# A change to a kernel

A Trainium2 kernel in Tile for eight cores. Each change is traced through the code before it is run; then its result is given, and at the end why.

## The inputs

From the reference program:

~~~python
kernel_name = 'mk_cond_seq_d1_seqx_r4_3995c1'
~~~

The reference program's inputs, by name, type and shape, before any split over the cores:

~~~text
x: bfloat16 [8, 512, 256]
cond_2048: bfloat16 [8, 512]
mask_BxS_ff1: bfloat16 [8, 512]
L0_cond_norm_w: bfloat16 [256]
L0_cond_norm_b: bfloat16 [256]
L0_cond_q_w: bfloat16 [256, 256]
L0_cond_q_b: bfloat16 [256]
L0_cond_k_w: bfloat16 [256, 256]
L0_cond_k_b: bfloat16 [256]
L0_cond_v_w: bfloat16 [256, 256]
L0_cond_v_b: bfloat16 [256]
L0_cond_emb_w: bfloat16 [512, 512]
L0_cond_emb_b: bfloat16 [512]
L0_cond_sb_norm_w: bfloat16 [256]
L0_cond_sb_norm_b: bfloat16 [256]
L0_cond_out_w: bfloat16 [256, 256]
L0_cond_out_b: bfloat16 [256]
~~~

## The kernel

This version passes the check below.

~~~python
from concourse import mybir
from concourse.libnrt import PhysicalAddress
from concourse.replica_groups import get_dma_mask_from_physical, logical_to_physical_core_id
BF = mybir.dt.bfloat16
F32 = mybir.dt.float32
AF = mybir.ActivationFunctionType
ALU = mybir.AluOpType
ET = mybir.EngineType
EPS = 1e-5
SHARD = ("core_a", "core_b", "hbm")
def input_shard_spec():
    return {
        "x": (SHARD, None, None),
        "cond_2048": (SHARD, None),
        "mask_BxS_ff1": (SHARD, None),
    }
def kernel(tc, ins, outs):
    nc = tc.nc
    out = outs[0]
    W = {k[len("L0_cond_"):]: v for k, v in ins.items() if k.startswith("L0_cond_")}
    x_d, cond_d, mask_d = ins["x"], ins["cond_2048"], ins["mask_BxS_ff1"]
    NB, G = 4, 2
    CH = [(0, 128, 0, 0), (128, 128, 1, 0), (256, 128, 2, 0), (384, 64, 3, 0), (448, 64, 3, 64)]
    with (
        tc.sbuf_pool(name="const", bufs=1) as cp,
        tc.sbuf_pool(name="work", bufs=2) as wp,
        tc.sbuf_pool(name="pp", bufs=6) as ppool,
        tc.psum_pool(name="sc", bufs=2) as scp,
        tc.psum_pool(name="mm", bufs=2) as mmp,
        tc.psum_pool(name="ya", bufs=2) as yap,
        tc.manual_schedule(engines={ET.PE, ET.Activation, ET.DVE, ET.Pool, ET.SP}),
    ):
        recv = [cp.tile([c[1], 8, 256], BF, name=f"recv{i}") for i, c in enumerate(CH)]
        x_sb = cp.tile([128, 4, 256], BF, name="x_sb")
        xr = x_d[0, :, :].rearrange("(p b) d -> b p d", b=4)
        wk = cp.tile([128, 2, 256], BF, name="wk")
        wq = cp.tile([128, 2, 256], BF, name="wq")
        wv = cp.tile([128, 2, 256], BF, name="wv")
        wo = cp.tile([128, 2, 256], BF, name="wo")
        we = cp.tile([128, 4, 512], BF, name="we")
        def wload(eng, t, src):
            eng.dma_start(out=t[:], in_=src.rearrange("(t p) o -> p t o", p=128))
        def col(eng, name, src, n):
            t = cp.tile([128, n], BF, name=name)
            eng.dma_start(out=t[:], in_=src.rearrange("(t p) -> p t", p=128))
            return t
        def xload(b):
            nc.sync.dma_start(out=x_sb[:, b, :], in_=xr[b])
        xload(0)
        wload(nc.scalar, wk, W["k_w"])
        nw = col(nc.sync, "nw", W["norm_w"][:], 2)
        wload(nc.scalar, wq, W["q_w"])
        xload(1)
        nb_ = col(nc.sync, "nb_", W["norm_b"][:], 2)
        xload(2)
        qb = col(nc.sync, "qb", W["q_b"][:], 2)
        xload(3)
        msk = cp.tile([128, 4], BF, name="msk")
        nc.sync.dma_start(out=msk[:], in_=mask_d[0, :].rearrange("(p b) -> p b", b=4))
        wload(nc.sync, wv, W["v_w"])
        vb = cp.tile([128, 256], BF, name="vb")
        nc.sync.dma_start(out=vb[:], in_=W["v_b"][None, :].to_broadcast([128, 256]))
        cnd = col(nc.sync, "cnd", cond_d[0, :], 4)
        wload(nc.sync, we, W["emb_w"])
        eb = col(nc.sync, "eb", W["emb_b"][:], 4)
        sw = col(nc.sync, "sw", W["sb_norm_w"][:], 2)
        sb = col(nc.sync, "sb", W["sb_norm_b"][:], 2)
        wload(nc.sync, wo, W["out_w"])
        ob = cp.tile([128, 256], BF, name="ob")
        nc.sync.dma_start(out=ob[:], in_=W["out_b"][None, :].to_broadcast([128, 256]))
        x_hi = cp.tile([64, 256], BF, name="x_hi")
        nc.sync.dma_start(out=x_hi[:], in_=xr[3, 64:128])
        ones = cp.tile([128, 128], BF, name="ones")
        nc.vector.memset(ones[:], 1.0)
        ident = cp.tile([128, 128], BF, name="ident")
        nc.gpsimd.affine_select(out=ident[:], in_=ones[:], pattern=[[1, 128]], compare_op=ALU.is_equal,
                                fill=0.0, base=0, channel_multiplier=-1)
        hm8 = cp.tile([128, 8], BF, name="hm8")
        nc.gpsimd.affine_select(out=hm8[:], in_=ones[:, 0:8], pattern=[[-16, 8]], compare_op=ALU.is_ge,
                                fill=0.0, base=0, channel_multiplier=1)
        nc.gpsimd.affine_select(out=hm8[:], in_=hm8[:], pattern=[[16, 8]], compare_op=ALU.is_ge,
                                fill=0.0, base=15, channel_multiplier=-1)
        hm = cp.tile([128, 8, 128], BF, name="hm")
        nc.scalar.activation(hm[:], hm8[:, :, None].to_broadcast([128, 8, 128]), AF.Copy)
        neghalf = cp.tile([128, 1], F32, name="neghalf")
        nc.gpsimd.memset(neghalf[:], -0.5)
        def f32cols(eng, name, src, n):
            t = cp.tile([128, n], F32, name=name)
            eng.tensor_copy(t[:], src[:])
            return t
        st = cp.tile([128, 4, 6], F32, name="st")
        mv = cp.tile([128, 4, 2], F32, name="mv")
        ve1 = cp.tile([128, 4], F32, name="ve1")
        rstd = cp.tile([128, 4], F32, name="rstd")
        z = cp.tile([128, 4, 256], BF, name="z")
        xnT = cp.tile([128, 2, 512], BF, name="xnT")
        kT = cp.tile([128, 2, 512], BF, name="kT")
        qT = cp.tile([128, 2, 512], BF, name="qT")
        qz = [cp.tile([128, 8, 512], BF, name=f"qz{g}") for g in range(G)]
        vx = cp.tile([128, 4, 16, 17], BF, name="vx")
        vbm = cp.tile([128, 4, 256], F32, name="vbm")
        xb = cp.tile([128, 4, 256], F32, name="xb")
        xbh = cp.tile([64, 256], F32, name="xbh")
        A = cp.tile([128, 2], F32, name="A")
        Bc = cp.tile([128, 2], F32, name="Bc")
        def stats(b):
            nc.vector.bn_stats(out=st[:, b, :], in_=x_sb[:, b, :])
            nc.vector.bn_aggr(out=mv[:, b, :], in_=st[:, b, :])
            nc.vector.tensor_scalar_add(ve1[:, b:b + 1], mv[:, b, 1:2], EPS)
            nc.gpsimd.tensor_tensor(rstd[:, b:b + 1], ve1[:, b:b + 1], neghalf[:], ALU.pow)
        def zed(b, eng):
            eng.tensor_scalar(z[:, b, :], x_sb[:, b, :], mv[:, b, 0:1], rstd[:, b:b + 1], ALU.subtract, ALU.mult)
        xT = {}
        def tr(b, pool, tag):
            xT[b] = pool.tile([128, 2, 128], BF, tag=tag, name="xT")
            for t in range(2):
                nc.tensor.transpose(xT[b][:, t, :], z[:, b, t * 128:(t + 1) * 128], ident[:])
        def evac_x(b, engs):
            for t in range(2):
                o, i = xnT[:, t, b * 128:(b + 1) * 128], xT[b][:, t, :]
                if engs[t] == "a":
                    nc.scalar.activation(o, i, AF.Identity, scale=nwf[:, t:t + 1], bias=nbf[:, t:t + 1])
                else:
                    nc.vector.tensor_scalar(o, i, nwf[:, t:t + 1], nbf[:, t:t + 1], ALU.mult, ALU.add)
        pj = {}
        def proj(w, b, key):
            ps = mmp.tile([128, 2, 128], F32, tag="mm", name="pj")
            for g in range(G):
                for t in range(2):
                    nc.tensor.matmul(ps[:, g, :], w[:, t, g * 128:(g + 1) * 128], xnT[:, t, b * 128:(b + 1) * 128],
                                     start=t == 0, stop=t == 1, skip_group_check=True)
            pj[key, b] = ps
        def evac_k(b, eng):
            o = kT[:, :, b * 128:(b + 1) * 128]
            if eng == "a":
                nc.scalar.copy(o, pj["k", b][:])
            else:
                nc.vector.tensor_copy(o, pj["k", b][:])
        def evac_q(b):
            nc.vector.tensor_tensor(qT[:, :, b * 128:(b + 1) * 128], pj["q", b][:],
                                    qbf[:, :, None].to_broadcast([128, 2, 128]), ALU.add)
        def expand(g, c, h0=0, h1=8):
            cs = slice(c * 128, (c + 1) * 128)
            nc.vector.tensor_mul(qz[g][:, h0:h1, cs], qT[:, g:g + 1, cs].to_broadcast([128, h1 - h0, 128]),
                                 hm[:, h0:h1, :])
        def vproj(b):
            ps = mmp.tile([128, 256], F32, tag="mm", name="pv")
            for t in range(2):
                nc.tensor.matmul(ps[:], xnT[:, t, b * 128:(b + 1) * 128], wv[:, t, :], start=t == 0, stop=t == 1)
            nc.vector.scalar_tensor_tensor(vx[:, b, :, 0:16], ps[:].rearrange("p (h l) -> p h l", l=16),
                                           mem[:, b:b + 1], vbm[:, b, :].rearrange("p (h l) -> p h l", l=16),
                                           ALU.mult, ALU.add)
        cs_ = {}
        def cond_silu():
            cf = cp.tile([128, 4], F32, name="cf")
            nc.vector.tensor_copy(cf[:], cnd[:])
            th = cp.tile([128, 4], F32, name="cth")
            nc.scalar.activation(th[:], cf[:], AF.Tanh, scale=0.5)
            sl = cp.tile([128, 4], F32, name="csl")
            nc.vector.scalar_tensor_tensor(sl[:], th[:], 1.0, cf[:], ALU.add, ALU.mult)
            slb = cp.tile([128, 4], BF, name="cslb")
            nc.vector.tensor_scalar_mul(slb[:], sl[:], 0.5)
            cs_["slb"] = slb
        def cond_mm(o):
            if o == 0:
                cs_["ps"] = mmp.tile([128, 4], F32, tag="mm", name="pe")
            for k in range(4):
                nc.tensor.matmul(cs_["ps"][:, o:o + 1], we[:, k, o * 128:(o + 1) * 128], cs_["slb"][:, k:k + 1],
                                 start=(o == 0 and k == 0), stop=(k == 3), skip_group_check=True)
        def cond_fin():
            ebf = f32cols(nc.vector, "ebf", eb, 4)
            e1 = cp.tile([128, 4], F32, name="e1")
            nc.vector.tensor_add(e1[:], cs_["ps"][:], ebf[:])
            swf, sbf = f32cols(nc.vector, "swf", sw, 2), f32cols(nc.vector, "sbf", sb, 2)
            nc.vector.scalar_tensor_tensor(A[:], e1[:, 0:2], 1.0, swf[:], ALU.add, ALU.mult)
            nc.vector.scalar_tensor_tensor(Bc[:], e1[:, 0:2], 1.0, sbf[:], ALU.add, ALU.mult)
            nc.vector.tensor_add(Bc[:], Bc[:], e1[:, 2:4])
        seq = [(0, g, range(8), [mb]) for mb in range(4) for g in range(2)]
        for c in (1, 2):
            seq += [(c, g, range(8), [mb]) for g in range(2) for mb in range(4)]
        seq += [(3, g, range(8), mbs) for g in range(2) for mbs in ([0, 1], [2, 3])]
        seq += [(4, g, range(h, h + 4), range(4)) for g in range(2) for h in (0, 4)]
        NT = len(seq)
        sc, P, ya = {}, {}, {}
        def qk(i):
            c, g, hs, mbs = seq[i]
            n0, n = CH[c][:2]
            s = scp.tile([128, 1024], F32, tag="s", name="s")
            w = len(hs) * n
            per = min(w, 512) // n
            o = 0
            for mb in mbs:
                for h in range(hs[0], hs[0] + len(hs), per):
                    nc.tensor.matmul(s[:, o:o + per * n], kT[:, g, mb * 128:(mb + 1) * 128],
                                     qz[g][:, h:h + per, n0:n0 + n], start=True, stop=True, skip_group_check=True)
                    o += per * n
            sc[i] = s
        def ex(i):
            P[i] = ppool.tile([128, 1024], BF, tag="p", name="p")
            nc.scalar.activation(P[i][:], sc.pop(i)[:], AF.Exp)
        started = set()
        def av(i):
            c, g, hs, mbs = seq[i]
            n = CH[c][1]
            p = P.pop(i)
            if c not in ya:
                ya[c] = yap.tile([n, 16, 17], F32, tag="y", name="y")
            o = 0
            for mb in mbs:
                for h in hs:
                    nc.tensor.matmul(ya[c][:, g * 8 + h, :], p[:, o:o + n], vx[:, mb, g * 8 + h, :],
                                     start=c not in started, stop=(mb == 3), skip_group_check=True)
                    started.add(c)
                    o += n
        E = {}
        def norm_begin(c):
            n = CH[c][1]
            E[c] = dict(rs=wp.tile([n, 16], F32, tag="rs", name="rs"),
                        yn=wp.tile([n, 16, 16], F32, tag="yn", name="yn"),
                        s2=wp.tile([n, 4, 6], F32, tag="s2", name="s2"))
        def norm(c, h0, h1, slot):
            e, y = E[c], ya[c]
            n = CH[c][1]
            nc.vector.reciprocal(e["rs"][:, h0:h1], y[:, h0:h1, 16])
            nc.vector.tensor_tensor(e["yn"][:, h0:h1, :], y[:, h0:h1, 0:16],
                                    e["rs"][:, h0:h1, None].to_broadcast([n, h1 - h0, 16]), ALU.mult)
            nc.vector.bn_stats(out=e["s2"][:, slot, :], in_=e["yn"][:, h0:h1, :].rearrange("p h l -> p (h l)"))
        def norm_end(c, slots):
            n = CH[c][1]
            e = E[c]
            m2 = wp.tile([n, 2], F32, tag="m2", name="m2")
            nc.vector.bn_aggr(out=m2[:], in_=e["s2"][:, 0:slots, :])
            v2 = wp.tile([n, 1], F32, tag="v2", name="v2")
            nc.vector.tensor_scalar_add(v2[:], m2[:, 1:2], EPS)
            r2 = wp.tile([n, 1], F32, tag="r2", name="r2")
            nc.gpsimd.tensor_tensor(r2[:], v2[:], neghalf[0:n, :], ALU.pow)
            e.update(m2=m2, r2=r2)
        def zz(c):
            n = CH[c][1]
            e = E[c]
            zb = wp.tile([n, 256], BF, tag="zb", name="zb")
            nc.vector.tensor_scalar(zb[:], e["yn"][:].rearrange("p h l -> p (h l)"), e["m2"][:, 0:1], e["r2"][:],
                                    ALU.subtract, ALU.mult)
            e["zb"] = zb
        def ztr(c):
            n = CH[c][1]
            e = E[c]
            zT = mmp.tile([128, 2, n], BF, tag="mm", name="zT")
            for t in range(2):
                nc.tensor.transpose(zT[:, t, :], e["zb"][:, t * 128:(t + 1) * 128], ident[0:n, 0:n])
            u = wp.tile([128, 2, n], F32, tag="u", name="u")
            for t in range(2):
                nc.vector.tensor_scalar(u[:, t, :], zT[:, t, :], A[:, t:t + 1], Bc[:, t:t + 1], ALU.mult, ALU.add)
            e["u"] = u
        def act(c):
            n = CH[c][1]
            e = E[c]
            th = wp.tile([128, 2, n], F32, tag="th", name="th")
            nc.scalar.activation(th[:], e["u"][:], AF.Tanh, scale=0.5)
            hT = wp.tile([128, 2, n], BF, tag="hT", name="hT")
            nc.vector.scalar_tensor_tensor(hT[:], th[:], 1.0, e["u"][:], ALU.add, ALU.mult)
            e["hT"] = hT
        orow = out.rearrange("r (p b) d -> b p r d", b=4)
        def fin(c, cc):
            n0, n, b, p0 = CH[c]
            e = E[c]
            po = mmp.tile([n, 256], F32, tag="mm", name="po")
            for t in range(2):
                nc.tensor.matmul(po[:], e["hT"][:, t, :], wo[:, t, :], start=t == 0, stop=t == 1)
            res = wp.tile([n, 256], BF, tag="res", name="res")
            xin = xbh[:] if p0 else xb[0:n, b, :]
            nc.vector.scalar_tensor_tensor(res[:], po[:], 0.5, xin, ALU.mult, ALU.add)
            nc.sync.dma_start(out=orow[b, p0:p0 + n, 0, :], in_=res[:])
            for arm in tc.SwitchCoreId([ET.Pool, ET.SP]):
                r = int(arm.logical) % 8
                base = int(arm.logical) - r
                dst = PhysicalAddress.from_phys(logical_to_physical_core_id(base))
                if r:
                    m = get_dma_mask_from_physical(arm.pa.phys, dst.phys)
                    cc.remote_dma(recv[c][:, r, :], res[:], remote_sem=cc.sems[c], pid=dst.pnc,
                                  routing_id=dst.rid, dma_engine_mask=m)
                else:
                    k = sum(get_dma_mask_from_physical(logical_to_physical_core_id(base + i), dst.phys).bit_count()
                            for i in range(1, 8))
                    if c == 0:
                        cc.wait_entry_barrier(synchronizes=[rv[:] for rv in recv])
                    cc.wait_inc(cc.sems[c], k, acquire=[recv[c][:]])
                    nc.sync.dma_start(out=orow[b, p0:p0 + n, 1:8, :], in_=recv[c][:, 1:8, :])
        stats(0)
        nwf = f32cols(nc.gpsimd, "nwf", nw, 2)
        nbf = f32cols(nc.gpsimd, "nbf", nb_, 2)
        zed(0, nc.vector)
        tr(0, yap, "y")
        evac_x(0, "da")
        stats(1)
        proj(wk, 0, "k")
        proj(wq, 0, "q")
        zed(1, nc.gpsimd)
        evac_k(0, "a")
        qbf = f32cols(nc.gpsimd, "qbf", qb, 2)
        evac_q(0)
        expand(0, 0, 0, 4)
        expand(0, 0, 4, 8)
        tr(1, yap, "y")
        qk(0)
        evac_x(1, "aa")
        proj(wk, 1, "k")
        expand(1, 0)
        stats(2)
        mskf = f32cols(nc.gpsimd, "mskf", msk, 4)
        em = cp.tile([128, 4], F32, name="em")
        nc.gpsimd.tensor_scalar(em[:], mskf[:], 1.0, 1.0e6, ALU.subtract, ALU.mult)
        nc.scalar.activation(em[:], em[:], AF.Exp)
        zed(2, nc.gpsimd)
        evac_k(1, "d")
        mem = cp.tile([128, 4], F32, name="mem")
        nc.gpsimd.tensor_mul(mem[:], em[:], mskf[:])
        nc.gpsimd.tensor_copy(vx[:, :, :, 16], em[:, :, None].to_broadcast([128, 4, 16]))
        def vbm_(b):
            nc.gpsimd.tensor_scalar_mul(vbm[:, b, :], vb[:], mem[:, b:b + 1])
        hooks = {}
        def at(i, *fs):
            hooks.setdefault(i, []).extend(fs)
        at(0, lambda: vbm_(0), lambda: tr(2, mmp, "mm"), lambda: evac_x(2, "dd"), lambda: stats(3),
           lambda: zed(3, nc.gpsimd), lambda: vproj(0))
        at(1, lambda: proj(wk, 2, "k"), lambda: evac_k(2, "d"), lambda: vbm_(1), lambda: vproj(1))
        at(2, lambda: tr(3, mmp, "mm"), lambda: evac_x(3, "dd"), lambda: vbm_(2))
        at(3, lambda: proj(wk, 3, "k"), lambda: evac_k(3, "d"), lambda: vproj(2), lambda: vbm_(3))
        at(4, lambda: proj(wq, 1, "q"), lambda: evac_q(1), lambda: vproj(3))
        at(5, lambda: expand(0, 1), cond_silu)
        at(6, lambda: expand(1, 1), lambda: proj(wq, 2, "q"), lambda: evac_q(2))
        at(7, lambda: proj(wq, 3, "q"), lambda: evac_q(3))
        for o in range(4):
            at(8 + o, lambda o=o: cond_mm(o))
        at(11, cond_fin)
        at(11, lambda: expand(0, 2), lambda: expand(1, 2))
        at(17, lambda: expand(0, 3), lambda: expand(1, 3))
        def xbs():
            for b in range(NB):
                nc.gpsimd.tensor_add(xb[:, b, :], x_sb[:, b, :], ob[:])
            nc.gpsimd.tensor_add(xbh[:], x_hi[:], ob[0:64, :])
        at(5, xbs)
        LAG = 1
        with tc.collective(replica_groups=[list(range(8))], shared_outs=[r[:] for r in recv], sems=len(CH)) as cc:
            for c, last in ((0, 7), (1, 15), (2, 23)):
                j = last + LAG
                at(j, lambda c=c: norm_begin(c), lambda c=c: norm(c, 0, 16, 0), lambda c=c: norm_end(c, 1),
                   lambda c=c: zz(c))
                d = 4 if c == 0 else 3
                at(j + d, lambda c=c: ztr(c))
                at(j + d + 2, lambda c=c: act(c))
                at(j + d + 3, lambda c=c: fin(c, cc))
            at(26, lambda: norm_begin(3), lambda: norm(3, 0, 8, 0))
            at(28, lambda: norm(3, 8, 16, 1), lambda: norm_end(3, 2), lambda: zz(3))
            at(29, lambda: norm_begin(4), lambda: norm(4, 0, 4, 0))
            at(30, lambda: norm(4, 4, 8, 1))
            at(31, lambda: ztr(3), lambda: norm(4, 8, 12, 2))
            for i in range(NT):
                if i + 1 < NT:
                    qk(i + 1)
                ex(i)
                if i - LAG >= 0:
                    av(i - LAG)
                for f in hooks.get(i, []):
                    f()
            av(NT - 1)
            act(3)
            norm(4, 12, 16, 3)
            norm_end(4, 4)
            fin(3, cc)
            zz(4)
            ztr(4)
            act(4)
            fin(4, cc)
~~~

## The check

Each version is built for the chip and then run in the instruction-level simulator with its race detector on. The run must end, and the outputs must be finite and agree with the reference within bounds. A version can fail by a data race, a semaphore race, a deadlock, NaN or inf, wrong values, a read of memory that it has not written, or a refusal by the build. The simulator fills memory that was never written with NaN and refuses most reads of bytes that still belong to an earlier tile. Tile gives a tile its slot at its first write; tiles of one tag take their slots in the order in which the code first writes them, while other ready work may be reordered; a deadlock over slots is found when the kernel is built. The race detector takes semaphore waits and drains, with what follows from them, as order. Queue order serves between TensorE's matmuls and transposes, except in the row-tile case below; on another engine it does not order a compute instruction's write after an earlier compute instruction's read, whatever the distance. It also counts as data races, when nothing orders them, two engines on one PSUM bank and 32-partition quadrant, reads included; two matmuls from different row tiles of one tiling mode into one bank and quadrant; and two Pool instructions in which different Q7 cores both read or both write the same 16 partitions, the cores being counted from each operand's start partition. A wait on an engine's compute instruction covers its earlier compute instructions. Most reads of SBUF or PSUM bytes last written under another tensor's name are refused, padding included.

## Change 1, to the kernel above

~~~diff
--- before.py
+++ after.py
@@ -20,17 +20,19 @@
     W = {k[len("L0_cond_"):]: v for k, v in ins.items() if k.startswith("L0_cond_")}
     x_d, cond_d, mask_d = ins["x"], ins["cond_2048"], ins["mask_BxS_ff1"]
     NB, G = 4, 2
-    CH = [(0, 128, 0, 0), (128, 128, 1, 0), (256, 128, 2, 0), (384, 64, 3, 0), (448, 64, 3, 64)]
+    NCH = 4
+    PIECES = [[(0, 128)], [(0, 128)], [(0, 128)], [(0, 64), (64, 128)]]
+    NSEM = sum(len(p) for p in PIECES)
     with (
         tc.sbuf_pool(name="const", bufs=1) as cp,
         tc.sbuf_pool(name="work", bufs=2) as wp,
-        tc.sbuf_pool(name="pp", bufs=6) as ppool,
+        tc.sbuf_pool(name="pp", bufs=7) as ppool,
         tc.psum_pool(name="sc", bufs=2) as scp,
         tc.psum_pool(name="mm", bufs=2) as mmp,
         tc.psum_pool(name="ya", bufs=2) as yap,
         tc.manual_schedule(engines={ET.PE, ET.Activation, ET.DVE, ET.Pool, ET.SP}),
     ):
-        recv = [cp.tile([c[1], 8, 256], BF, name=f"recv{i}") for i, c in enumerate(CH)]
+        recv = [[cp.tile([128, 8, 256], BF, name=f"recv{c}_{k}") for k in range(len(PIECES[c]))] for c in range(NCH)]
         x_sb = cp.tile([128, 4, 256], BF, name="x_sb")
         xr = x_d[0, :, :].rearrange("(p b) d -> b p d", b=4)
         wk = cp.tile([128, 2, 256], BF, name="wk")
@@ -47,16 +49,16 @@
         def xload(b):
             nc.sync.dma_start(out=x_sb[:, b, :], in_=xr[b])
         xload(0)
-        wload(nc.scalar, wk, W["k_w"])
+        xload(1)
         nw = col(nc.sync, "nw", W["norm_w"][:], 2)
-        wload(nc.scalar, wq, W["q_w"])
-        xload(1)
         nb_ = col(nc.sync, "nb_", W["norm_b"][:], 2)
+        wload(nc.sync, wk, W["k_w"])
+        wload(nc.sync, wq, W["q_w"])
         xload(2)
         qb = col(nc.sync, "qb", W["q_b"][:], 2)
-        xload(3)
         msk = cp.tile([128, 4], BF, name="msk")
         nc.sync.dma_start(out=msk[:], in_=mask_d[0, :].rearrange("(p b) -> p b", b=4))
+        xload(3)
         wload(nc.sync, wv, W["v_w"])
         vb = cp.tile([128, 256], BF, name="vb")
         nc.sync.dma_start(out=vb[:], in_=W["v_b"][None, :].to_broadcast([128, 256]))
@@ -68,8 +70,6 @@
         wload(nc.sync, wo, W["out_w"])
         ob = cp.tile([128, 256], BF, name="ob")
         nc.sync.dma_start(out=ob[:], in_=W["out_b"][None, :].to_broadcast([128, 256]))
-        x_hi = cp.tile([64, 256], BF, name="x_hi")
-        nc.sync.dma_start(out=x_hi[:], in_=xr[3, 64:128])
         ones = cp.tile([128, 128], BF, name="ones")
         nc.vector.memset(ones[:], 1.0)
         ident = cp.tile([128, 128], BF, name="ident")
@@ -84,13 +84,18 @@
         nc.scalar.activation(hm[:], hm8[:, :, None].to_broadcast([128, 8, 128]), AF.Copy)
         neghalf = cp.tile([128, 1], F32, name="neghalf")
         nc.gpsimd.memset(neghalf[:], -0.5)
+        wz = cp.tile([128, 512], BF, name="wz")
+        nc.vector.memset(wz[:], 0.0)
+        warm = scp.tile([128, 1024], F32, tag="s", name="warm")
+        def heat(n, w=512):
+            for _ in range(n):
+                nc.tensor.matmul(warm[:, 0:w], wz[:, 0:128], wz[:, 0:w], start=True, stop=True, skip_group_check=True)
         def f32cols(eng, name, src, n):
             t = cp.tile([128, n], F32, name=name)
             eng.tensor_copy(t[:], src[:])
             return t
         st = cp.tile([128, 4, 6], F32, name="st")
         mv = cp.tile([128, 4, 2], F32, name="mv")
-        ve1 = cp.tile([128, 4], F32, name="ve1")
         rstd = cp.tile([128, 4], F32, name="rstd")
         z = cp.tile([128, 4, 256], BF, name="z")
         xnT = cp.tile([128, 2, 512], BF, name="xnT")
@@ -100,14 +105,13 @@
         vx = cp.tile([128, 4, 16, 17], BF, name="vx")
         vbm = cp.tile([128, 4, 256], F32, name="vbm")
         xb = cp.tile([128, 4, 256], F32, name="xb")
-        xbh = cp.tile([64, 256], F32, name="xbh")
         A = cp.tile([128, 2], F32, name="A")
         Bc = cp.tile([128, 2], F32, name="Bc")
         def stats(b):
             nc.vector.bn_stats(out=st[:, b, :], in_=x_sb[:, b, :])
             nc.vector.bn_aggr(out=mv[:, b, :], in_=st[:, b, :])
-            nc.vector.tensor_scalar_add(ve1[:, b:b + 1], mv[:, b, 1:2], EPS)
-            nc.gpsimd.tensor_tensor(rstd[:, b:b + 1], ve1[:, b:b + 1], neghalf[:], ALU.pow)
+        def rs_(b):
+            nc.gpsimd.scalar_tensor_tensor(rstd[:, b:b + 1], mv[:, b, 1:2], EPS, neghalf[:], ALU.add, ALU.pow)
         def zed(b, eng):
             eng.tensor_scalar(z[:, b, :], x_sb[:, b, :], mv[:, b, 0:1], rstd[:, b:b + 1], ALU.subtract, ALU.mult)
         xT = {}
@@ -123,22 +127,23 @@
                 else:
                     nc.vector.tensor_scalar(o, i, nwf[:, t:t + 1], nbf[:, t:t + 1], ALU.mult, ALU.add)
         pj = {}
-        def proj(w, b, key):
-            ps = mmp.tile([128, 2, 128], F32, tag="mm", name="pj")
-            for g in range(G):
+        def proj(w, b, key, gs=(0, 1)):
+            if (key, b) not in pj:
+                pj[key, b] = mmp.tile([128, 2, 128], F32, tag="mm", name="pj")
+            for g in gs:
                 for t in range(2):
-                    nc.tensor.matmul(ps[:, g, :], w[:, t, g * 128:(g + 1) * 128], xnT[:, t, b * 128:(b + 1) * 128],
+                    nc.tensor.matmul(pj[key, b][:, g, :], w[:, t, g * 128:(g + 1) * 128],
+                                     xnT[:, t, b * 128:(b + 1) * 128],
                                      start=t == 0, stop=t == 1, skip_group_check=True)
-            pj[key, b] = ps
-        def evac_k(b, eng):
-            o = kT[:, :, b * 128:(b + 1) * 128]
+        def evac_k(b, eng, g0=0, g1=2):
+            o, i = kT[:, g0:g1, b * 128:(b + 1) * 128], pj["k", b][:, g0:g1, :]
             if eng == "a":
-                nc.scalar.copy(o, pj["k", b][:])
+                nc.scalar.copy(o, i)
             else:
-                nc.vector.tensor_copy(o, pj["k", b][:])
-        def evac_q(b):
-            nc.vector.tensor_tensor(qT[:, :, b * 128:(b + 1) * 128], pj["q", b][:],
-                                    qbf[:, :, None].to_broadcast([128, 2, 128]), ALU.add)
+                nc.vector.tensor_copy(o, i)
+        def evac_q(b, g0=0, g1=2):
+            nc.vector.tensor_tensor(qT[:, g0:g1, b * 128:(b + 1) * 128], pj["q", b][:, g0:g1, :],
+                                    qb[:, g0:g1, None].to_broadcast([128, g1 - g0, 128]), ALU.add)
         def expand(g, c, h0=0, h1=8):
             cs = slice(c * 128, (c + 1) * 128)
             nc.vector.tensor_mul(qz[g][:, h0:h1, cs], qT[:, g:g + 1, cs].to_broadcast([128, h1 - h0, 128]),
@@ -175,16 +180,15 @@
             nc.vector.scalar_tensor_tensor(A[:], e1[:, 0:2], 1.0, swf[:], ALU.add, ALU.mult)
             nc.vector.scalar_tensor_tensor(Bc[:], e1[:, 0:2], 1.0, sbf[:], ALU.add, ALU.mult)
             nc.vector.tensor_add(Bc[:], Bc[:], e1[:, 2:4])
-        seq = [(0, g, range(8), [mb]) for mb in range(4) for g in range(2)]
+        seq = [(0, g, range(8), [mb]) for mbs in ((0, 1), (2, 3)) for g in range(2) for mb in mbs]
         for c in (1, 2):
             seq += [(c, g, range(8), [mb]) for g in range(2) for mb in range(4)]
-        seq += [(3, g, range(8), mbs) for g in range(2) for mbs in ([0, 1], [2, 3])]
-        seq += [(4, g, range(h, h + 4), range(4)) for g in range(2) for h in (0, 4)]
+        seq += [(3, g, range(h, h + 2), range(4)) for g in range(2) for h in (0, 2, 4, 6)]
         NT = len(seq)
         sc, P, ya = {}, {}, {}
         def qk(i):
             c, g, hs, mbs = seq[i]
-            n0, n = CH[c][:2]
+            n0, n = c * 128, 128
             s = scp.tile([128, 1024], F32, tag="s", name="s")
             w = len(hs) * n
             per = min(w, 512) // n
@@ -201,7 +205,7 @@
         started = set()
         def av(i):
             c, g, hs, mbs = seq[i]
-            n = CH[c][1]
+            n = 128
             p = P.pop(i)
             if c not in ya:
                 ya[c] = yap.tile([n, 16, 17], F32, tag="y", name="y")
@@ -214,36 +218,34 @@
                     o += n
         E = {}
         def norm_begin(c):
-            n = CH[c][1]
+            n = 128
             E[c] = dict(rs=wp.tile([n, 16], F32, tag="rs", name="rs"),
                         yn=wp.tile([n, 16, 16], F32, tag="yn", name="yn"),
                         s2=wp.tile([n, 4, 6], F32, tag="s2", name="s2"))
         def norm(c, h0, h1, slot):
             e, y = E[c], ya[c]
-            n = CH[c][1]
+            n = 128
             nc.vector.reciprocal(e["rs"][:, h0:h1], y[:, h0:h1, 16])
             nc.vector.tensor_tensor(e["yn"][:, h0:h1, :], y[:, h0:h1, 0:16],
                                     e["rs"][:, h0:h1, None].to_broadcast([n, h1 - h0, 16]), ALU.mult)
             nc.vector.bn_stats(out=e["s2"][:, slot, :], in_=e["yn"][:, h0:h1, :].rearrange("p h l -> p (h l)"))
         def norm_end(c, slots):
-            n = CH[c][1]
+            n = 128
             e = E[c]
             m2 = wp.tile([n, 2], F32, tag="m2", name="m2")
             nc.vector.bn_aggr(out=m2[:], in_=e["s2"][:, 0:slots, :])
-            v2 = wp.tile([n, 1], F32, tag="v2", name="v2")
-            nc.vector.tensor_scalar_add(v2[:], m2[:, 1:2], EPS)
             r2 = wp.tile([n, 1], F32, tag="r2", name="r2")
-            nc.gpsimd.tensor_tensor(r2[:], v2[:], neghalf[0:n, :], ALU.pow)
+            nc.gpsimd.scalar_tensor_tensor(r2[:], m2[:, 1:2], EPS, neghalf[:], ALU.add, ALU.pow)
             e.update(m2=m2, r2=r2)
         def zz(c):
-            n = CH[c][1]
+            n = 128
             e = E[c]
             zb = wp.tile([n, 256], BF, tag="zb", name="zb")
             nc.vector.tensor_scalar(zb[:], e["yn"][:].rearrange("p h l -> p (h l)"), e["m2"][:, 0:1], e["r2"][:],
                                     ALU.subtract, ALU.mult)
             e["zb"] = zb
         def ztr(c):
-            n = CH[c][1]
+            n = 128
             e = E[c]
             zT = mmp.tile([128, 2, n], BF, tag="mm", name="zT")
             for t in range(2):
@@ -253,7 +255,7 @@
                 nc.vector.tensor_scalar(u[:, t, :], zT[:, t, :], A[:, t:t + 1], Bc[:, t:t + 1], ALU.mult, ALU.add)
             e["u"] = u
         def act(c):
-            n = CH[c][1]
+            n = 128
             e = E[c]
             th = wp.tile([128, 2, n], F32, tag="th", name="th")
             nc.scalar.activation(th[:], e["u"][:], AF.Tanh, scale=0.5)
@@ -262,71 +264,83 @@
             e["hT"] = hT
         orow = out.rearrange("r (p b) d -> b p r d", b=4)
         def fin(c, cc):
-            n0, n, b, p0 = CH[c]
-            e = E[c]
-            po = mmp.tile([n, 256], F32, tag="mm", name="po")
+            e = E[c]
+            po = mmp.tile([128, 256], F32, tag="mm", name="po")
             for t in range(2):
                 nc.tensor.matmul(po[:], e["hT"][:, t, :], wo[:, t, :], start=t == 0, stop=t == 1)
-            res = wp.tile([n, 256], BF, tag="res", name="res")
-            xin = xbh[:] if p0 else xb[0:n, b, :]
-            nc.vector.scalar_tensor_tensor(res[:], po[:], 0.5, xin, ALU.mult, ALU.add)
-            nc.sync.dma_start(out=orow[b, p0:p0 + n, 0, :], in_=res[:])
+            res = wp.tile([128, 256], BF, tag="res", name="res")
+            nc.vector.scalar_tensor_tensor(res[:], po[:], 0.5, xb[:, c, :], ALU.mult, ALU.add)
+            nc.sync.dma_start(out=orow[c, :, 0, :], in_=res[:])
+            s0 = sum(len(p) for p in PIECES[:c])
             for arm in tc.SwitchCoreId([ET.Pool, ET.SP]):
                 r = int(arm.logical) % 8
                 base = int(arm.logical) - r
                 dst = PhysicalAddress.from_phys(logical_to_physical_core_id(base))
-                if r:
-                    m = get_dma_mask_from_physical(arm.pa.phys, dst.phys)
-                    cc.remote_dma(recv[c][:, r, :], res[:], remote_sem=cc.sems[c], pid=dst.pnc,
-                                  routing_id=dst.rid, dma_engine_mask=m)
-                else:
-                    k = sum(get_dma_mask_from_physical(logical_to_physical_core_id(base + i), dst.phys).bit_count()
-                            for i in range(1, 8))
-                    if c == 0:
-                        cc.wait_entry_barrier(synchronizes=[rv[:] for rv in recv])
-                    cc.wait_inc(cc.sems[c], k, acquire=[recv[c][:]])
-                    nc.sync.dma_start(out=orow[b, p0:p0 + n, 1:8, :], in_=recv[c][:, 1:8, :])
+                k = sum(get_dma_mask_from_physical(logical_to_physical_core_id(base + i), dst.phys).bit_count()
+                        for i in range(1, 8))
+                if c == 0 and not r:
+                    cc.wait_entry_barrier(synchronizes=[rv[:] for rvs in recv for rv in rvs])
+                for i, (p0, p1) in enumerate(PIECES[c]):
+                    rv = recv[c][i]
+                    if r:
+                        m = get_dma_mask_from_physical(arm.pa.phys, dst.phys)
+                        cc.remote_dma(rv[p0:p1, r, :], res[p0:p1, :], remote_sem=cc.sems[s0 + i], pid=dst.pnc,
+                                      routing_id=dst.rid, dma_engine_mask=m)
+                    else:
+                        cc.wait_inc(cc.sems[s0 + i], k, acquire=[rv[:]])
+                        nc.sync.dma_start(out=orow[c, p0:p1, 1:8, :], in_=rv[p0:p1, 1:8, :])
+        heat(9)
         stats(0)
         nwf = f32cols(nc.gpsimd, "nwf", nw, 2)
+        rs_(0)
         nbf = f32cols(nc.gpsimd, "nbf", nb_, 2)
+        stats(1)
+        rs_(1)
         zed(0, nc.vector)
         tr(0, yap, "y")
+        heat(2)
+        zed(1, nc.vector)
         evac_x(0, "da")
-        stats(1)
-        proj(wk, 0, "k")
-        proj(wq, 0, "q")
-        zed(1, nc.gpsimd)
-        evac_k(0, "a")
-        qbf = f32cols(nc.gpsimd, "qbf", qb, 2)
-        evac_q(0)
+        proj(wk, 0, "k", [0])
+        proj(wq, 0, "q", [0])
+        stats(2)
+        rs_(2)
+        tr(1, yap, "y")
+        proj(wk, 0, "k", [1])
+        proj(wq, 0, "q", [1])
+        evac_k(0, "a", 0, 1)
+        evac_q(0, 0, 1)
         expand(0, 0, 0, 4)
         expand(0, 0, 4, 8)
-        tr(1, yap, "y")
+        evac_x(1, "aa")
         qk(0)
-        evac_x(1, "aa")
+        evac_k(0, "a", 1, 2)
+        evac_q(0, 1, 2)
+        expand(1, 0)
         proj(wk, 1, "k")
-        expand(1, 0)
-        stats(2)
+        evac_k(1, "a")
         mskf = f32cols(nc.gpsimd, "mskf", msk, 4)
         em = cp.tile([128, 4], F32, name="em")
         nc.gpsimd.tensor_scalar(em[:], mskf[:], 1.0, 1.0e6, ALU.subtract, ALU.mult)
         nc.scalar.activation(em[:], em[:], AF.Exp)
-        zed(2, nc.gpsimd)
-        evac_k(1, "d")
+        zed(2, nc.vector)
+        tr(2, mmp, "mm")
         mem = cp.tile([128, 4], F32, name="mem")
         nc.gpsimd.tensor_mul(mem[:], em[:], mskf[:])
         nc.gpsimd.tensor_copy(vx[:, :, :, 16], em[:, :, None].to_broadcast([128, 4, 16]))
-        def vbm_(b):
+        for b in range(NB):
             nc.gpsimd.tensor_scalar_mul(vbm[:, b, :], vb[:], mem[:, b:b + 1])
+        stats(3)
+        rs_(3)
+        evac_x(2, "dd")
         hooks = {}
         def at(i, *fs):
             hooks.setdefault(i, []).extend(fs)
-        at(0, lambda: vbm_(0), lambda: tr(2, mmp, "mm"), lambda: evac_x(2, "dd"), lambda: stats(3),
-           lambda: zed(3, nc.gpsimd), lambda: vproj(0))
-        at(1, lambda: proj(wk, 2, "k"), lambda: evac_k(2, "d"), lambda: vbm_(1), lambda: vproj(1))
-        at(2, lambda: tr(3, mmp, "mm"), lambda: evac_x(3, "dd"), lambda: vbm_(2))
-        at(3, lambda: proj(wk, 3, "k"), lambda: evac_k(3, "d"), lambda: vproj(2), lambda: vbm_(3))
-        at(4, lambda: proj(wq, 1, "q"), lambda: evac_q(1), lambda: vproj(3))
+        at(0, lambda: proj(wk, 2, "k"), lambda: evac_k(2, "d"), lambda: zed(3, nc.vector), lambda: vproj(0))
+        at(1, lambda: tr(3, mmp, "mm"), lambda: evac_x(3, "dd"), lambda: vproj(1))
+        at(2, lambda: proj(wk, 3, "k"), lambda: evac_k(3, "d"))
+        at(3, lambda: vproj(2), lambda: vproj(3))
+        at(4, lambda: proj(wq, 1, "q"), lambda: evac_q(1))
         at(5, lambda: expand(0, 1), cond_silu)
         at(6, lambda: expand(1, 1), lambda: proj(wq, 2, "q"), lambda: evac_q(2))
         at(7, lambda: proj(wq, 3, "q"), lambda: evac_q(3))
@@ -338,37 +352,34 @@
         def xbs():
             for b in range(NB):
                 nc.gpsimd.tensor_add(xb[:, b, :], x_sb[:, b, :], ob[:])
-            nc.gpsimd.tensor_add(xbh[:], x_hi[:], ob[0:64, :])
         at(5, xbs)
-        LAG = 1
-        with tc.collective(replica_groups=[list(range(8))], shared_outs=[r[:] for r in recv], sems=len(CH)) as cc:
-            for c, last in ((0, 7), (1, 15), (2, 23)):
-                j = last + LAG
+        avs = {4: [0, 1], 5: [2], 6: [3, 4], 7: [5], 8: [6, 7]}
+        avs.update({i: [i - 1] for i in range(9, NT)})
+        with tc.collective(replica_groups=[list(range(8))], shared_outs=[r[:] for rs in recv for r in rs],
+                           sems=NSEM) as cc:
+            for c in range(3):
+                j = 8 * c + 8
                 at(j, lambda c=c: norm_begin(c), lambda c=c: norm(c, 0, 16, 0), lambda c=c: norm_end(c, 1),
                    lambda c=c: zz(c))
                 d = 4 if c == 0 else 3
                 at(j + d, lambda c=c: ztr(c))
                 at(j + d + 2, lambda c=c: act(c))
                 at(j + d + 3, lambda c=c: fin(c, cc))
-            at(26, lambda: norm_begin(3), lambda: norm(3, 0, 8, 0))
-            at(28, lambda: norm(3, 8, 16, 1), lambda: norm_end(3, 2), lambda: zz(3))
-            at(29, lambda: norm_begin(4), lambda: norm(4, 0, 4, 0))
-            at(30, lambda: norm(4, 4, 8, 1))
-            at(31, lambda: ztr(3), lambda: norm(4, 8, 12, 2))
+            at(26, lambda: norm_begin(3))
+            at(28, lambda: norm(3, 0, 8, 0))
+            at(31, lambda: norm(3, 8, 14, 1))
             for i in range(NT):
                 if i + 1 < NT:
                     qk(i + 1)
                 ex(i)
-                if i - LAG >= 0:
-                    av(i - LAG)
+                for j in avs.get(i, []):
+                    av(j)
                 for f in hooks.get(i, []):
                     f()
             av(NT - 1)
+            norm(3, 14, 16, 2)
+            norm_end(3, 3)
+            zz(3)
+            ztr(3)
             act(3)
-            norm(4, 12, 16, 3)
-            norm_end(4, 4)
             fin(3, cc)
-            zz(4)
-            ztr(4)
-            act(4)
-            fin(4, cc)
~~~

### Trace

1. The diff, hunk by hunk.
 - `CH` becomes `NCH`, `PIECES`, `NSEM` (1+1+1+2 = 5); `pp` goes from 6 to 7 buffers; `recv` becomes nested lists, five tiles of [128, 8, 256].
 - Loads: `wk` and `wq` move to `nc.sync`; `x_hi` goes.
 - New `wz`, `warm` (tag `s`) and `heat`; `ve1` and `xbh` go; `rs_` is split out of `stats`.
 - `proj` takes `gs`; `evac_k` and `evac_q` take group ranges; `qbf` gives way to `qb`.
 - `seq` is reordered for chunk 0, and chunks 3 and 4 merge into chunk 3. `n` becomes 128 throughout.
 - `norm_end` uses Pool `scalar_tensor_tensor`; `v2` goes.
 - `fin` loops over pieces, with semaphores `s0 + i`.
 - The prologue and hooks are reordered; `avs` replaces `LAG`; the tail normalises chunk 3 in three slots.

2. Names. Is a removed name still read? `CH` was used in `recv`, `qk`, `av`, the norm family, `zz`, `ztr`, `act`, `fin` and `sems=len(CH)`; all are replaced. `x_hi` and `xbh` were used in `xbs` and `fin`; both uses go. `qbf` was read only in `evac_q`, `ve1` only in `stats`, `LAG` only in the loop section. None remains.

3. Space. PSUM: `s` is 2 x 4096 bytes (four banks), `mm` two banks, `y` two banks, eight in all. `warm` shares tag `s`, so nothing is added. In SBUF each `recv` tile is 4096 bytes per partition, five before and after; `wz` adds 1024, one `p` buffer adds 2048, and `x_hi` and `xbh` give some back. Growth is small.

4. `warm`. Does it block the `s` slots? First writes in order: `warm` (`heat(9)`), s0, s1, s2. s1 takes the slot of `warm`, whose last access is `heat(2)`, on PE before `qk(0)`. s2 takes that of s0, after `ex(0)`. `warm[:, 0:512]` is exactly one bank, is never read, and its operand `wz` is filled by `nc.vector.memset(wz[:], 0.0)` first. s1 writes all 1024 columns before `ex(1)` reads them. Closed.

5. Split projection. PE order: k0 g0, q0 g0, `tr(1)`, k0 g1, q0 g1. The g1 matmul with `start` clears bits over the whole bank, as the Trainium skill's PSUM page states, but not data. The g0 sums are complete by then (t = 0 and 1 both issued), so nothing is lost. Can the g1 writes collide with the g0 evacuation? `evac_k(0, "a", 0, 1)` is traced after `proj(wk, 0, "k", [1])`, and Tile orders same-bank accesses of two engines within a tensor, so the evacuation waits. k0 and q0 are different banks, so ACT and DVE do not meet. Closed.

6. `mm` slots, in write order: k0, q0, k1, xT2, k2, pv0, xT3, pv1, k3, pv2, pv3, q1, q2, q3, pe, zT0, po0 and so on. k1 needs both k0 evacuations, which are traced earlier. xT2 needs q0, last read by `evac_q(0, 1, 2)`, earlier. k2 needs `evac_k(1, "a")`, pv0 needs `evac_x(2, "dd")`, xT3 needs `evac_k(2)`, pv1 needs the read of pv0, k3 needs `evac_x(3)`; all precede. pe stays open from hook 8 to 11, and the next use, zT0, is at 8 + 4 = 12. No reuse waits on later code.

7. `y` slots: xT0, xT1, ya0, ya1, ya2, ya3. ya0 at i = 4 follows `evac_x(0)`; ya2 starts at i = 17 after `norm(0, ...)` at 8; ya3 starts at i = 25 after `norm(1, ...)` at 16. Closed.

8. Attention order. Chunk 0 is now g0 mb0, g0 mb1, g1 mb0, g1 mb1, then the same with mb2, mb3. `qk(1)` needs k1, evacuated before the loop. `qk(2)` at i = 1 needs `expand(1, 0)`, done. `qk(4)` at i = 3 needs k2 (hook 0), `qk(5)` at i = 4 needs k3 (hook 2). `qk(8)` at i = 7 needs chunk 1 expanded (hook 5), `qk(12)` hook 6, `qk(16)` hook 11, `qk(24)` hook 17. All written first.

9. `avs`: i = 4 gives 0, 1; 5 gives 2; 6 gives 3, 4; 7 gives 5; 8 gives 6, 7; 9 to 31 give i − 1; 31 comes last. Each runs once. At i = 4 five P tiles are live, under 7. `vx` blocks 0, 1 are ready at hook 1 and 2, 3 at hook 3, ahead of `av(0)` at 4. Column 16 and `vbm` are written in the prologue.

10. Chunk 3. Two heads by four mb: w = 256, per = 2, four matmuls of 256 columns at 0, 256, 512, 768, none crossing a 512-column bank. `av` walks mb then h with o in steps of 128, the same layout. Only the first matmul has `start`; later heads find clear bits and overwrite, then accumulate, as the Trainium skill's PSUM page describes.
 After `av(27)` at i = 28, heads 0–7 are final: `norm(3, 0, 8, 0)`. After `av(30)` at i = 31, tiles 28, 29, 30 give heads 8–13: `norm(3, 8, 14, 1)`. After `av(31)`, heads 14–15. `zz(3)` reads all 16 heads, all written.

11. Statistics of unequal length. Slots now hold 128, 96 and 32 elements, where equal slots stood before. Does `bn_aggr` weigh by count? The Trainium skill does not say. Six outputs per slot fit two triples (count, mean, spread), which would carry the weight; an unweighted mean would err. This stays a small risk, though only `s2[:, 0:3]`, all written, is read.

12. Pool `scalar_tensor_tensor(rstd, mv[:, b, 1:2], EPS, neghalf, add, pow)`: (var + EPS)^−0.5, the same mathematics as the removed pair. Operands are SBUF F32 [128, 1] at partition 0, so no PSUM on Pool and the same cores own the partitions. Pool already ran `ALU.pow`. That Pool accepts this form is not shown; a small build risk. `neghalf` is set earlier on Pool, and each core reads its own partitions.

13. `evac_q`: in0 is PSUM F32, in1 `qb` is bf16 SBUF with broadcast. One PSUM input only, which the PSUM page allows. Each stream is converted to fp32 on read; the value equals the old cast. The `qb` DMA is traced first.

14. Engine order. Pool: `rs_(2)`, `mskf`, `em`, `mem` (after ACT exp), `vx`, `vbm`, `rs_(3)`. ACT runs the em exp before `ex(0)`, so `zed(3, nc.vector)` on DVE waits on nothing later. With the fixed queues following the code, every wait points back.

15. Collective. Semaphores: c = 0, 1, 2 use 0, 1, 2; c = 3 has s0 = 3 and uses 3, 4; `sems=NSEM` is 5. Each sender posts one remote DMA per piece; the receiver waits `k`, the sum over seven masks, per semaphore, one wait each. Does a piece miscount? Both 64- and 128-partition transfers met this same mask count before. Writes go to `rv[p0:p1, r, :]`; reads take `rv[p0:p1, 1:8, :]`, so unwritten halves and row 0 are never read. The barrier lists all five tiles and precedes the first wait.
 `res` has two buffers; c = 2 reuses that of c = 0 under Tile's tracking, and both pieces of c = 3 only read it. Output rows `orow[c, p0:p1]` with `xb[:, c, :]` match the old b = c mapping.

16. Weighing. No certain fault stands. The riskiest new access is the early read of `ya[3]` heads 8–13 at i = 31, closed by `avs.update({i: [i - 1] ...})`, which puts `av(30)` before it. What remains is the legality of Pool `scalar_tensor_tensor` and the weighting in `bn_aggr`, both likely sound. The forecast is a pass.

Verdict before the run: it passes the check (chance of passing: 82 in 100).

### Result

The version was refused by the build.

~~~text
ValueError: I-195: Engine Pool is invalid for TensorScalarPtr instruction. Must be DVE. A scalar_tensor_tensor runs only on the Vector engine (DVE), and the compiler refuses the program. Use nc.vector.scalar_tensor_tensor
~~~

## Trying a fix

Step 12 named this risk. The refused Pool `scalar_tensor_tensor` (I-195, TensorScalarPtr) stands in `rs_` and again in `norm_end`; the change introduced both. The repair must supply (var + EPS)^-0.5 by forms Pool accepts, so an add and the old `tensor_tensor` pow replace each.

~~~diff
--- before.py
+++ after.py
@@ -112,5 +112,6 @@
             nc.vector.bn_aggr(out=mv[:, b, :], in_=st[:, b, :])
         def rs_(b):
-            nc.gpsimd.scalar_tensor_tensor(rstd[:, b:b + 1], mv[:, b, 1:2], EPS, neghalf[:], ALU.add, ALU.pow)
+            nc.gpsimd.tensor_scalar_add(rstd[:, b:b + 1], mv[:, b, 1:2], EPS)
+            nc.gpsimd.tensor_tensor(rstd[:, b:b + 1], rstd[:, b:b + 1], neghalf[:], ALU.pow)
         def zed(b, eng):
             eng.tensor_scalar(z[:, b, :], x_sb[:, b, :], mv[:, b, 0:1], rstd[:, b:b + 1], ALU.subtract, ALU.mult)
@@ -236,5 +237,6 @@
             nc.vector.bn_aggr(out=m2[:], in_=e["s2"][:, 0:slots, :])
             r2 = wp.tile([n, 1], F32, tag="r2", name="r2")
-            nc.gpsimd.scalar_tensor_tensor(r2[:], m2[:, 1:2], EPS, neghalf[:], ALU.add, ALU.pow)
+            nc.gpsimd.tensor_scalar_add(r2[:], m2[:, 1:2], EPS)
+            nc.gpsimd.tensor_tensor(r2[:], r2[:], neghalf[:], ALU.pow)
             e.update(m2=m2, r2=r2)
         def zz(c):
~~~

No `scalar_tensor_tensor` remains on Pool. The pow form passed before, and Pool already ran immediate-scalar arithmetic for `em`. The intermediate stays in `rstd` or `r2`, so no tile is added; both operations start at partition 0, and Tile orders the in-place pair. The refusal may have hidden another fault, such as the weighting of the 128, 96 and 32 element slots in `bn_aggr`. That is the main remaining risk, and a pass is likely. Chance of passing: 85 in 100.

The patched version passed the check.

The run confirms that the build accepts both two-instruction forms and that the outputs agree within bounds; the patched version was not run on a chip. The patch cures the fault for the check: no `scalar_tensor_tensor` is left on Pool, and no other place needs mending. It gives up the single fused instruction in `rs_` and `norm_end` but keeps the epsilon add off DVE. Neither hunk was tested alone.

## Why change 1 failed

The rule that decides the case comes from the message: a `scalar_tensor_tensor` runs only on the Vector engine. Before the change these lines were safe because the add and the power were two instructions, `nc.vector.tensor_scalar_add` into `ve1` or `v2` and then `nc.gpsimd.tensor_tensor` with `ALU.pow`, each on an engine that takes its form.

On a chip. The build refuses this version, so no program exists and nothing reaches a chip.

The trace in hindsight. Step 12 saw the risk but weighed it too lightly, and step 16 ranked it among the points "both likely sound". Step 12 leaned on "Pool already ran `ALU.pow`", but that was in a `tensor_tensor`; an ALU operation accepted in one instruction says nothing of another instruction. The printed code gave a hint: in the passing kernel every `scalar_tensor_tensor` is on `nc.vector`, while Pool runs `tensor_tensor`, `tensor_scalar`, `tensor_add` and copies. That is evidence, not the rule.

Step 11 left the weighting of `bn_aggr` open for slots of 128, 96 and 32 elements. The patched version keeps those three slots and passed, so the doubt closed as far as the check's bounds can tell.

To carry over. When a change fuses two instructions into one on another engine, check that this engine accepts that instruction, not only its ALU operations; a `scalar_tensor_tensor` belongs on the Vector engine.
